# A change to a kernel

A Trainium2 kernel in raw Bass. Each change is traced through the code before it is run; then its result is given, and at the end why.

## The inputs

From the reference program:

~~~python
kernel_name = 'mk_early_fusion_d1_tok_img512_r4_da2f59'
~~~

The reference program's inputs, by name, type and shape:

~~~text
x: float32 [128, 3, 196, 196]
txt: float32 [128, 128, 128]
L0_tok_W: float32 [128, 588]
L0_tok_b: float32 [128]
L0_tok_token: float32 [1, 128]
L0_tok_pos: float32 [197, 128]
L0_attn_Wk: float32 [128, 32]
L0_attn_bk: float32 [32]
L0_attn_Wq: float32 [128, 32]
L0_attn_bq: float32 [32]
L0_attn_Wv: float32 [128, 128]
L0_attn_bv: float32 [128]
L0_attn_set_weights: float32 [4]
L0_attn_pos_freqs: float32 [8]
L0_attn_Wg: float32 [128, 128]
L0_attn_bg: float32 [128]
L0_attn_pos_weight: float32 [1]
L0_attn_Wo: float32 [128, 128]
L0_attn_bo: float32 [128]
L0_ffn_gate_w: float32 [64, 128]
L0_ffn_w1: float32 [64, 128, 64]
L0_ffn_w3: float32 [64, 128, 64]
L0_ffn_w2: float32 [64, 64, 128]
L0_ffn_sw1: float32 [128, 128]
L0_ffn_sw3: float32 [128, 128]
L0_ffn_sw2: float32 [128, 128]
~~~

## The kernel

This version passes the check below. Parts that the changes do not touch are left out, as marked.

~~~python
from contextlib import ExitStack
import numpy as np
import concourse.bass as bass
from concourse import mybir
F32 = mybir.dt.float32
BF16 = mybir.dt.bfloat16
I32 = mybir.dt.int32
U32 = mybir.dt.uint32
ALU = mybir.AluOpType
ACT = mybir.ActivationFunctionType
AX = mybir.AxisListType
B, C, H, G = 128, 3, 196, 14
P = H // G
D = 128
# ... lines 15 to 19 left out
E, TOPK, CAP, FH = 64, 2, 256, 64
PAIRS = B // 2
TILE = 128
TILES = [(0, TILE), (TILE, NIMG - TILE), (NIMG, NTXT)]
NT = len(TILES)
# ... lines 25 to 32 left out
W_COL, E_COL, P_COL, T_COL = D, D + 2, D + 4, D + 6
ROW = D + 7
SLOTS = E * CAP
TOKENS = B * L
SPARE = 4 * TILE
# ... lines 38 to 49 left out
for _n, _w in (("ident", 128), ("below", 128), ("mask", 2 * L), ("maskn", 2 * L), ("invn", L), ("iota", CAP),
               ("pos", L), ("tok", 2 * NT), ("sel", SETS), ("delta", 1), ("dpos", 1), ("dump", 8)):
# ... lines 52 to 54 left out
def constants():
# ... lines 56 to 65 left out
    q1 = np.arange(TILE, L)[None, :]
    m1 = (p + TILE <= q1) & (p < T1)
# ... lines 68 to 70 left out
    n = np.concatenate([invn[:, 0:L], invn[:, TILE:L], invn[:, NIMG:L]], 1)
# ... lines 72 to 74 left out
    put("iota", np.arange(CAP)[None, :])
# ... lines 76 to 80 left out
    put("dump", TOKENS + p + TILE * (np.arange(8)[None, :] % 4))
    return t
class Pair:
# ... lines 84 to 90 left out
    def runs(self):
        return self.j is not None or 0 <= self.c < PAIRS
# ... lines 93 to 96 left out
    def number(self):
        return self.c if self.j is None else self.twice + self.c
# ... lines 99 to 103 left out
TAIL0 = PAIRS - 4
def steps(eng, body, begin=0):
# ... lines 106 to 113 left out
    for k in range(TAIL0, PAIRS + SKEW):
        body(Pair(None, None, k))
def wait(eng, sem, pair, back=0):
    q = pair.back(back)
    if q.j is not None or 0 <= q.c < PAIRS:
        eng.wait_ge(sem, q.count())
def wait_dma(eng, sems, pair, each, back=0):
    q = pair.back(back)
    if q.j is not None or q.c >= 0:
        eng.wait_ge(sems[q.u], q.uses() * (16 * each))
class Experts:
    def __init__(self, j, m):
        self.j, self.m = j, m
    def number(self):
        return self.j * 4 + self.m
    def next(self):
        return Experts(self.j, self.m + 1)
    @property
    def u(self):
        return self.m % 2
    @property
    def load(self):
        return self.m % 4
    def fixed(self):
        return isinstance(self.j, int)
def expert_pairs(eng, body):
    turns = E // 8
    for m in range(4):
        body(Experts(0, m))
    with eng.Fori(1, turns - 1) as j:
        for m in range(4):
            body(Experts(j, m))
    for m in range(4):
        body(Experts(turns - 1, m))
def wait_expert(eng, sem, pair, back=0, each=1):
    n = pair.number() + (1 - back)
    if not pair.fixed() or n > 0:
        eng.wait_ge(sem, n * each)
def is_first(pair):
    return pair.fixed() and pair.number() == 0
def is_last(pair):
    return pair.fixed() and pair.number() == E // 2 - 1
def program(nc, t, out, slots_d):
    ctx = ExitStack()
    with ctx:
        def sb(name, shape, dt=F32):
            return ctx.enter_context(nc.sbuf_tensor(name, shape, dt))
        def sem(name):
            return ctx.enter_context(nc.semaphore(name))
        def sems(name):
            return [sem(f"{name}{u}") for u in range(2)]
        const = sb("const", [128, CW])
        def cst(name, p=128):
            a, b = CONST[name]
            return const[0:p, a:b]
        ident = cst("ident")
# ... lines 170 to 185 left out
        gate_raw = sb("gate_raw", [E, D])
        gate_t = sb("gate_t", [D, E])
# ... lines 188 to 201 left out
        neg_half = sb("neg_half", [128, 2 * NT])
# ... lines 203 to 206 left out
        h_t = sb("h_t", [D, 2, 2 * TILE])
# ... lines 208 to 242 left out
        lg_t = sb("lg_t", [2 * E, L])
        lg = sb("lg", [128, 2 * NT, E])
        top = sb("top", [128, 2 * NT, 8])
        topi = sb("topi", [128, 2 * NT, 8], U32)
        hot = sb("hot", [128, 2, 2 * NT, E], BF16)
        both = sb("both", [128, 2 * NT + 1, E], BF16)
        cnt = sb("cnt", [128, 2 * NT, E], BF16)
        picked = sb("picked", [128, 2, 2 * NT, E], BF16)
# ... lines 251 to 253 left out
        carry = sb("carry", [128, 2, E])
# ... lines 255 to 273 left out
        def part(*shape):
            n = int(np.prod(shape))
            a = flat_x[:, at[0]:at[0] + n]
            at[0] += n
            names = "abcd"[:len(shape)]
            return a.rearrange(f"p ({' '.join(names)}) -> p {' '.join(names)}", **dict(zip(names, shape)))
        spare = sb("spare", [128, 3])
        rows = part(4, 4, ROW)
        w13 = part(4, 2, 2 * FH)
        w2 = part(4, D)
        xe_t = part(2, 4 * TILE)
        ae = part(2, CAP)
        ge = part(2, CAP)
        ecur = sb("ecur", [128, 2, 4])
        esel = sb("esel", [128, 4])
# ... lines 289 to 309 stand in the diff
        s_late, s_wtok = sem("s_late"), sem("s_wtok")
        s_pre_v, s_pre_a, s_pre_p, s_pre_pe = sem("s_pre_v"), sem("s_pre_a"), sem("s_pre_p"), sem("s_pre_pe")
        s_setup = sem("s_setup")
        s_xin, s_txt, s_store, s_scat = sems("s_xin"), sems("s_txt"), sems("s_store"), sems("s_scat")
        s_spread = [sems(f"s_spread{n}") for n in range(COPIES)]
        names = """pe_tok pe_th pe_tx pe_k pe_q pe_v pe_g pe_sc pe_pf pe_pa pe_ta1 pe_ta pe_tx2 pe_f1 pe_lgt pe_f3 pe_lg pe_wo pe_o
            v_ht v_bnt v_st1 v_mm1 v_dd1 v_vs1 v_ve1 v_nb1 v_qn v_v v_ma v_mb v_w v_u v_tot v_hb v_hbo v_h2 v_st2 v_mm2 v_dd2
            v_vs2 v_ve2 v_nb2 v_su v_max v_lohi v_imax v_idx v_hot v_both v_cnt v_pick v_place v_over v_slot v_fin
            v_rlo v_sgl v_sg v_ssum v_sinv v_meta
# ... lines 319 to 329 stand in the diff
        N_LATE = 8 + 4 + 6 + 3
        colr = lambda n: t[n].rearrange("(h o) -> h o", o=1)
        row = lambda n, w: t[n].rearrange("(o h) -> o h", o=1).to_broadcast([128, w])
        @block.sync
        def _(sp):
            sp.dma_start(w_raw[:, :, :], t["L0_tok_W"].rearrange("h (a b) -> h a b", b=P)).then_inc(s_wload, 16)
            sp.dma_start(const[:, :], t["consts"]).then_inc(s_const, 16)
            sp.dma_start(pos_raw[:, 0, :], t["L0_tok_pos"][0:TILE, :]).then_inc(s_wload, 16)
            sp.dma_start(pos_raw[0:T1, 1, :], t["L0_tok_pos"][TILE:NIMG, :]).then_inc(s_wload, 16)
            sp.dma_start(tok_col[:, :], t["L0_tok_token"].rearrange("o h -> h o")).then_inc(s_wload, 16)
            sp.dma_start(b_col[:, :], t["L0_tok_b"].rearrange("(h o) -> h o", o=1)).then_inc(s_wload, 16)
# ... lines 341 to 354 left out
            def empty_slots(part):
                sp.wait_ge(s_pre_p, 3)
                init_v = slots_d.rearrange("(n i p) r -> n p i r", p=128, i=8)
                for n in range(part * SLOTS // (128 * 8 * 2), (part + 1) * SLOTS // (128 * 8 * 2)):
                    sp.dma_start(init_v[n], init_rows[:, :, :]).then_inc(s_init, 16)
                if part == 1:
                    sp.dma_start(out[TOKENS:TOKENS + SPARE, :].rearrange("(i p) d -> p i d", p=128), init_rows[:, 0:4, 0:D])\
                        .then_inc(s_init, 16)
            def load(q):
                n = q.number()
                for i in range(2):
                    one = t["x"][bass.ds(n * 2 + i, 1)] if q.j is not None else t["x"][2 * q.c + i:2 * q.c + i + 1]
                    for c in range(C):
                        src = one[:, c].rearrange("o (g r) w -> r (o g) w", r=P)
                        dst = raw[i * CP + c * P:i * CP + (c + 1) * P, q.u, :].rearrange("r (g w) -> r g w", w=H)
                        sp.dma_start(dst, src).then_inc(s_xin[q.u], 16)
            def text(q):
# ... lines 372 to 374 left out
                n = q.number()
                txt = t["txt"][bass.ds(n * 2, 2)] if q.j is not None else t["txt"][2 * q.c:2 * q.c + 2]
# ... lines 377 to 383 left out
            def store(q):
                sp.wait_ge(S["v_fin"], q.count())
                n = q.number()
                o = out[bass.ds(n * (2 * L), 2 * L), :] if q.j is not None else out[q.c * 2 * L:(q.c + 1) * 2 * L, :]
                o = o.rearrange("(s l) d -> l s d", s=2)
                f = fin[:, q.u, :, :].rearrange("p (s t) d -> p t s d", s=2)
                for i, (t0, nt) in enumerate(TILES):
                    sp.dma_start(o[t0:t0 + nt], f[0:nt, i]).then_inc(s_store[q.u], 16)
            def body(k):
                if k.back(-1).runs():
                    text(k.back(-1))
                if k.back(-3).runs():
# ... lines 396 to 398 left out
                    load(k.back(-3))
                if k.back(3).runs():
                    store(k.back(3))
                if k.back(-2).runs():
                    wait(sp, S["pe_tok"], k.back(-2), 2)
                    spread(k.back(-2), 0)
                    spread(k.back(-2), 2)
                    spread(k.back(-2), 1)
                if first(k.back(-2)):
                    late_loads()
                for part in range(2):
# ... lines 410 to 431 stand in the diff
            g = nc.gpsimd
            g.memset(neg_half[:, :], -0.5)
            g.memset(freq[:, :], 0.0).then_inc(s_pre_p, 1)
            g.memset(init_rows[:, :, 0:E_COL], 0.0).then_inc(s_pre_p, 1)
            g.memset(init_rows[:, :, E_COL:P_COL], -1.0)
            g.memset(init_rows[:, :, P_COL:T_COL], 0.0)
            pool.wait_ge(s_const, 16)
            g.tensor_copy(init_rows[:, :, T_COL], cst("dump")).then_inc(s_pre_p, 1)
            pool.wait_ge(s_pre_p, 3)
            def rstd(ve, rs, q, s_ve, s_rs):
                wait(pool, s_ve, q)
                g.tensor_tensor(out=rs[:, q.u], in0=ve[:, q.u], in1=neg_half[:, :], op=ALU.pow).then_inc(s_rs, 1)
            def scatter(q, s):
                for i, (t0, nt) in enumerate(TILES):
                    for r in range(TOPK):
                        g.indirect_dma_start(
                            out=slots_d, out_offset=bass.IndirectOffsetOnAxis(
                                ap=slot[0:nt, q.u, r, s * NT + i:s * NT + i + 1], axis=0),
                            in_=xs[0:nt, q.u, s * NT + i, :], in_offset=None, bounds_check=SLOTS - 1,
                            oob_is_err=False).then_inc(s_scat[q.u], 16)
            def body(k):
# ... lines 453 to 456 left out
                if k.back(3).runs():
                    wait(pool, S["v_slot"], k, 3)
                    wait(pool, S["v_meta"], k, 3)
                    if first(k.back(3)):
                        pool.wait_ge(s_init, 16 * (SLOTS // 1024 + 1))
                    wait(pool, S["p_go"], k, 4)
                    g.tensor_tensor(out=spare[:, 2:3], in0=neg_half[:, 0:1], in1=neg_half[:, 1:2], op=ALU.add)\
                        .then_inc(S["p_go"], 1)
                    for s in range(2):
                        scatter(k.back(3), s)
            steps(pool, body)
            for u in range(2):
# ... lines 469 to 487 stand in the diff
            def turn_columns(q, n):
                b0, nb = CHUNKS[n]
                wait_dma(act, s_xin, q, 2 * C)
                wait_dma(act, s_spread[n], q, 2, 1)
                a.activation(cols[:, b0:b0 + nb, :],
                             raw[:, q.u, :].rearrange("p (t b) -> p b t", b=P)[:, b0:b0 + nb, :], ACT.Copy)\
                    .then_inc(S[f"a_d{n}"], 1)
            act.wait_ge(s_pre_p, 1)
            for i in range(2):
                act.dma_start(freq[i * 32:i * 32 + PLANES, :], colr("L0_attn_pos_freqs")).then_inc(s_small, 16)
# ... lines 498 to 516 left out
            def normal_2(z):
                act.wait_ge(S["v_nb2"], z.count())
                wait_dma(act, s_scat, z, 4 * NT, 2)
# ... lines 520 to 549 left out
            def logit_rows(z):
                act.wait_ge(S["pe_lg"], z.count())
                wait(act, S["v_imax"], z, 1)
                a.activation(lg[:, :, :].rearrange("p (s t) e -> p t s e", s=2),
                             bank[:, 5, 0:2 * NT * E].rearrange("p (t s e) -> p t s e", s=2, e=E), ACT.Copy).then_inc(S["a_lg"], 1)
# ... lines 555 to 561 left out
            def distance(k):
# ... lines 563 to 565 left out
                a.activation(ph_a[:, :, :], ph_t[:, :, :], ACT.Abs, bias=cst("delta")).then_inc(S["a_abs"], 1)
# ... lines 567 to 615 left out
            def expert(q):
                wait_expert(act, X["e_tr"], q)
                wait_expert(act, X["e_z"], q, 2)
                a.activation(xe_t[:, q.u, :], bank[:, q.u, :], ACT.Copy).then_inc(X["e_xt"], 1)
                wait_expert(act, X["e_z"], q)
                wait_expert(act, X["e_g"], q, 2)
                a.activation(ae[:, q.u, :], bank[:, 2 + q.u, 0:CAP], ACT.Silu).then_inc(X["e_silu"], 1)
            expert_pairs(act, expert)
        @block.tensor
        def _(pe):
            mm = nc.tensor.matmul
# ... lines 627 to 632 left out
            tr(bank[:, 4, 0:TILE], pos_raw[:, 0, :], ident)
            tr(bank[:, 4, TILE:NIMG], pos_raw[0:T1, 1, :], ident[0:T1, 0:T1])
            tr(bank[:, 5, 0:E], gate_raw[:, :], ident[0:E, 0:E]).then_inc(s_pre_pe, 1)
            def position_products():
                pe.wait_ge(s_pre_a, 3)
                mm(bank[:, 2, 0:L], feat[:, 0:TILE], feat[:, :], start=True, stop=True)
                mm(bank[:, 3, 0:L - TILE], feat[:, TILE:2 * TILE], feat[:, TILE:L], start=True, stop=False,
                   skip_group_check=True)
                mm(bank[:, 3, L - TILE:L], feat[:, NIMG:L], feat[:, NIMG:L], start=False, stop=True,
                   skip_group_check=True).then_inc(s_pre_pe, 1)
                pe.wait_ge(s_setup, 1)
            def token(k):
# ... lines 645 to 649 left out
                for m in range(SHIFT):
                    r = slice(0, KROWS if m + (COPIES - 1) * SHIFT < P else KROWS - CP)
                    ins = mm(bank[:, 7, 0:2 * PATCHES], w_tok[r, m, :], xk[r, k.u, :, m, :],
                             start=(m == 0), stop=(m == SHIFT - 1))
                ins.then_inc(S["pe_tok"], 1)
            def gates(y):
# ... lines 656 to 658 left out
                for s in range(2):
                    ins = mm(bank[:, 5 + s, 0:L], wg[:, :], x_t[:, s, :], start=True, stop=True)
                ins.then_inc(S["pe_g"], 1)
            def token_rows(k):
                pe.wait_ge(S["v_ht"], k.count())
                for s in range(2):
                    for i in range(2):
                        ins = tr(bank[:, 7, (2 * s + i) * D:(2 * s + i + 1) * D], h_t[:, s, i * TILE:(i + 1) * TILE], ident)
                ins.then_inc(S["pe_th"], 1)
            def shared_out(w):
# ... lines 669 to 671 left out
                for s in range(2):
                    for i, (t0, _) in enumerate(TILES):
                        ins = mm(bank[:, 1 + s, i * D:(i + 1) * D], su[:, s, t0:t0 + TILE], sw2[:, :], start=True, stop=True)
                ins.then_inc(S["pe_o"], 1)
            def scores(y):
# ... lines 677 to 681 left out
                for i, (t0, _) in enumerate(TILES):
                    for s in range(2):
                        r = slice(64 * s, 64 * s + 64)
                        b = 6 - 2 * s
                        dst = (bank[:, b, 0:L], bank[:, b + 1, 0:L - TILE], bank[:, b + 1, L - TILE:L])[i]
                        ins = mm(dst, kq[r, y.u, 0, t0:t0 + TILE], qn[r, y.u, t0:L], start=(i < 2), stop=(i != 1),
                                 skip_group_check=True)
                ins.then_inc(S["pe_sc"], 1)
            def counts(w):
# ... lines 691 to 694 left out
                mm(bank[:, 0, 0:n * E], below[:, :], flat, start=True, stop=False)
                for i in range(2 * NT):
                    nt = TILES[i % NT][1]
                    src = both[0:nt, i:i + 1, :].to_broadcast([nt, n - 1 - i, E])
                    ins = mm(bank[:, 0, (i + 1) * E:n * E], ones[0:nt, :], src, start=False, stop=(i == 2 * NT - 1))
                ins.then_inc(S["pe_pf"], 1)
            def position_out(y):
# ... lines 702 to 704 left out
                for s in range(2):
                    for i, (t0, nt) in enumerate(TILES):
                        c0 = (0, L, L + L - TILE)[i]
                        ins = mm(bank[:, 2 + s, t0:L], v[0:nt, y.u, s, i, :], pos_a[0:nt, c0:c0 + L - t0],
                                 start=(i == 0), stop=(i == NT - 1))
                ins.then_inc(S["pe_pa"], 1)
            def phase_out(y, s):
                for i, (t0, nt) in enumerate(TILES):
                    c0 = (0, L, L + L - TILE)[i]
                    ins = mm(bank[:, s, t0:L], v[0:nt, y.u, s, i, :],
# ... lines 715 to 725 left out
            def transpose_2(z):
                pe.wait_ge(S["a_x2"], z.count())
                wait(pe, S["v_mb"], z, -1)
                for s in range(2):
                    for i, (t0, nt) in enumerate(TILES):
                        ins = tr(bank[:, 4 + s, t0:t0 + nt], xs[0:nt, z.u, s * NT + i, 0:D], ident[0:nt, 0:nt])
                ins.then_inc(S["pe_tx2"], 1)
            def shared_1(z):
                pe.wait_ge(S["a_x2t"], z.count())
                for s in (1, 0):
                    ins = mm(bank[:, 4 + s, 0:L], sw1[:, :], x2_t[:, s, :], start=True, stop=True)
                ins.then_inc(S["pe_f1"], 1)
            def logits(z):
                wait(pe, S["v_ma"], z, -1)
                for s in range(2):
                    ins = mm(bank[E * s:E * s + E, 7, 0:L], gate_t[:, :], x2_t[:, s, :], start=True, stop=True)
                ins.then_inc(S["pe_lgt"], 1)
            def shared_3a(z):
                wait(pe, S["v_ma"], z, -1)
                mm(bank[:, 6, 0:L], sw3[:, :], x2_t[:, 0, :], start=True, stop=True)
            def transpose_1(k):
                pe.wait_ge(S["a_xh"], k.count())
                wait(pe, S["v_u"], k, 1)
                for s in range(2):
                    for i, (t0, nt) in enumerate(TILES):
                        ins = tr(bank[:, s, t0:t0 + nt], xh[0:nt, s * NT + i, :], ident[0:nt, 0:nt])
                ins.then_inc(S["pe_tx"], 1)
            def shared_3b(z):
                pe.wait_ge(S["a_lgt"], z.count())
                mm(bank[:, 7, 0:L], sw3[:, :], x2_t[:, 1, :], start=True, stop=True).then_inc(S["pe_f3"], 1)
            def logit_rows(z):
                pe.wait_ge(S["a_lgt"], z.count())
                pe.wait_ge(S["a_sl"], z.count())
                for i, (t0, _) in enumerate(TILES):
                    ins = tr(bank[:, 5, i * TILE:(i + 1) * TILE], lg_t[:, t0:t0 + TILE], ident)
                ins.then_inc(S["pe_lg"], 1)
            def project(y):
                pe.wait_ge(S["v_tot"], y.count())
                for s in range(2):
                    for i, (t0, _) in enumerate(TILES):
                        ins = mm(bank[:, 2 + s, i * D:(i + 1) * D], tot[:, s, t0:t0 + TILE], wo[:, :], start=True, stop=True)
                ins.then_inc(S["pe_wo"], 1)
            def values(k):
                pe.wait_ge(S["a_xt"], k.count())
                for s in range(2):
                    for i, (t0, _) in enumerate(TILES):
                        ins = mm(bank[:, s, i * D:(i + 1) * D], x_t[:, s, t0:t0 + TILE], wv[:, :], start=True, stop=True)
                ins.then_inc(S["pe_v"], 1)
            def keys(k):
                wait(pe, S["a_lg"], k, 2)
                for s in range(2):
                    ins = mm(bank[64 * s:64 * s + 64, 5, 0:L], wk[:, :], x_t[:, s, :], start=True, stop=True)
                ins.then_inc(S["pe_k"], 1)
            def queries(k):
                wait(pe, S["v_su"], k, 2)
                for s in range(2):
                    ins = mm(bank[64 * s:64 * s + 64, 6, 0:L], wq[:, :], x_t[:, s, :], start=True, stop=True)
# ... lines 783 to 822 left out
            def turn(q):
                pe.wait_ge(e_load[q.load], (q.j + (q.m // 4 + 1)) * 64)
                wait_expert(pe, X["e_xt"], q, 2)
                for i in range(4):
                    ins = tr(bank[:, q.u, i * TILE:(i + 1) * TILE], rows[:, q.load, i, 0:D], ident)
                ins.then_inc(X["e_tr"], 1)
            def hidden(q):
                wait_expert(pe, X["e_xt"], q)
                wait_expert(pe, X["e_g"], q, 2)
                for i in range(2):
                    for e in range(2):
                        ins = mm(bank[64 * e:64 * e + 64, 2 + q.u, i * CAP:(i + 1) * CAP],
                                 w13[:, q.load, i, e * FH:(e + 1) * FH], xe_t[:, q.u, e * CAP:(e + 1) * CAP],
                                 start=True, stop=True)
                ins.then_inc(X["e_z"], 1)
# ... lines 838 to 844 stand in the diff
                        ins = mm(bank[:, 4 + 2 * e + q.u, i * D:(i + 1) * D], ge[r, q.u, i * TILE:(i + 1) * TILE],
                                 w2[r, q.load, :], start=True, stop=True)
                ins.then_inc(X["e_y0"], 1)
            def combine(q, back):
# ... lines 849 to 858 stand in the diff
                    turn(q)
                    hidden(q)
                if not is_last(q):
                    turn(q.next())
                if not is_first(q):
                    combine(q, 1)
                result(q)
                if not is_last(q):
                    hidden(q.next())
                else:
                    combine(q, 0)
            expert_pairs(pe, expert)
        @block.vector
        def _(dve):
            vv = nc.vector
            TS, TT, STT = vv.tensor_scalar, vv.tensor_tensor, vv.scalar_tensor_tensor
# ... lines 875 to 879 left out
            vv.memset(w_pad[:, SHIFT - 1, (COPIES - 1) * CP:KROWS], 0.0)
            vv.memset(h_t[:, :, NIMG:2 * TILE], 0.0)
            vv.memset(both[:, 2 * NT, :], 0.0)
            vv.memset(carry[:, 1, :], 0.0)
            vv.memset(ones[:, :], 1.0)
            vv.memset(half_pi[:, :], float(np.pi / 2))
            for i in range(4):
                vv.memset(ecur[:, 1, i:i + 1], float(i // 2 - 2))
            link(vv.memset(feat[:, :], 0.0))
            dve.wait_ge(s_wload, 16 * N_W)
            for n in range(COPIES):
                cols = min(SHIFT, P - n * SHIFT)
                ins = vv.tensor_copy(w_pad[:, 0:cols, n * CP:(n + 1) * CP],
# ... lines 893 to 896 left out
            vv.tensor_copy(below[:, :], cst("below"))
            TS(xs[:, 0, :, T_COL], cst("tok"), -4.0 * L, None, ALU.add)
            TS(xs[:, 1, :, T_COL], cst("tok"), -2.0 * L, None, ALU.add)
            l_row = cst("pos", 40)
            link(vv.reduce_max(wcol[:, 0:1], setw[:, :], AX.X))
            TS(setx[:, 0:SETS], setw[:, :], wcol[:, 0:1], None, ALU.subtract).then_inc(s_pre_v, 1)
            dve.wait_ge(s_pre_pe, 1)
            for m in range(SHIFT):
                ins = vv.tensor_copy(w_tok[:, m, :], bank[0:KROWS, m // 4, (m % 4) * D:(m % 4 + 1) * D])
            ins.then_inc(s_wtok, 1)
            link(TS(ph[:, 0, :], l_row, freq[:, :], TWO_PI, ALU.mult, ALU.mult))
            link(TS(ph[:, 1, :], ph[:, 0, :], float(1 / (2 * np.pi)), None, ALU.mult))
            link(TS(ph[:, 2, :], ph[:, 1, :], ROUND, None, ALU.add))
            link(TS(ph[:, 1, :], ph[:, 2, :], -ROUND, None, ALU.add))
            link(STT(ph[:, 2, :], ph[:, 1, :], -TP1, ph[:, 0, :], ALU.mult, ALU.add))
            link(STT(ph[:, 3, :], ph[:, 1, :], -TP2, ph[:, 2, :], ALU.mult, ALU.add))
            link(STT(ph[:, 2, :], ph[:, 1, :], -TP3, ph[:, 3, :], ALU.mult, ALU.add))
            link(TS(ph[:, 0, :], ph[:, 2, :], cst("dpos", 40), None, ALU.subtract))
            link(STT(ph[:, 3, :], ph[:, 0, :], -1.0, ph[:, 0, :], ALU.mult, ALU.max))
            link(TS(ph[:, 2, :], ph[:, 3, :], -1.0, float(np.pi / 2), ALU.mult, ALU.add))
            TS(ph[:, 1, :], ph[:, 2, :], -PI_LOW, PI_LOW, ALU.max, ALU.min).then_inc(s_pre_v, 1)
            dve.wait_ge(s_pre_a, 2)
            link(vv.reciprocal(wcol[:, 3:4], wcol[:, 1:2]))
            link(TS(setx[:, 2 * SETS:3 * SETS], setx[:, SETS:2 * SETS], wcol[:, 3:4], None, ALU.mult))
            link(TT(setx[:, 3 * SETS:4 * SETS], setx[:, 2 * SETS:3 * SETS], cst("sel"), ALU.mult))
            link(vv.reduce_sum(wcol[:, 4:5], setx[:, 3 * SETS:4 * SETS], AX.X))
            TS(wn[:, :], cst("invn"), wcol[:, 4:5], None, ALU.mult)
            link(TS(wcol[:, 5:6], wcol[:, 2:3], 1.0, None, ALU.add))
            link(vv.reciprocal(wcol[:, 6:7], wcol[:, 5:6]))
            dve.wait_ge(s_pre_pe, 2)
            TS(pos_t[:, 1:NIMG], bank[:, 4, 1:NIMG], b_col[:, :], None, ALU.add)
            for s in range(2):
                TS(h_t[:, s, 0:1], bank[:, 4, 0:1], tok_col[:, :], None, ALU.add)
            vv.tensor_copy(gate_t[:, :], bank[:, 5, 0:E])
            dve.wait_ge(s_late, 16 * N_LATE)
            TS(bg_half[:, :], bg_col[:, :], 0.5, None, ALU.mult)
            dve.wait_ge(s_pre_pe, 3)
            link(STT(pos_a[:, 0:L], bank[:, 2, 0:L], wcol[:, 6:7], cst("maskn")[:, 0:L], ALU.mult, ALU.mult))
            link(STT(pos_a[:, L:2 * L], bank[:, 3, 0:L], wcol[:, 6:7], cst("maskn")[:, L:2 * L], ALU.mult, ALU.mult))
            vv.memset(wcol[:, 7:8], 0.0).then_inc(s_setup, 1)
            stats = {"1": (st1, ms1, dm1, m21, dd1, vs1, ve1), "2": (st2, ms2, dm2, m22, dd2, vs2, ve2)}
            def moments(q, n):
# ... lines 939 to 941 left out
                TT(ms[:, q.u], st[:, q.u, :, mean[0]], st[:, q.u, :, mean[1]], ALU.add)
                TT(dm[:, :], st[:, q.u, :, mean[0]], st[:, q.u, :, mean[1]], ALU.subtract)
                TT(m2[:, :], st[:, q.u, :, square[0]], st[:, q.u, :, square[1]], ALU.add).then_inc(S["v_mm" + n], 1)
            def square(q, n):
                st, ms, dm, m2, dd, vs, ve = stats[n]
                wait(dve, S["v_mm" + n], q)
                TT(dd[:, :], dm[:, :], dm[:, :], ALU.mult).then_inc(S["v_dd" + n], 1)
            def total(q, n):
                st, ms, dm, m2, dd, vs, ve = stats[n]
                wait(dve, S["v_dd" + n], q)
                STT(vs[:, :], dd[:, :], D / 4.0, m2[:, :], ALU.mult, ALU.add).then_inc(S["v_vs" + n], 1)
            def scaled(q, n):
                st, ms, dm, m2, dd, vs, ve = stats[n]
                wait(dve, S["v_vs" + n], q)
                TS(ve[:, q.u], vs[:, :], 1.0 / D, LN_EPS, ALU.mult, ALU.add).then_inc(S["v_ve" + n], 1)
            def token_sum(k):
                dve.wait_ge(S["pe_tok"], k.count())
                wait(dve, S["pe_th"], k, 1)
                TT(h_t[:, :, 1:NIMG], bank[:, 7, 0:2 * PATCHES].rearrange("p (s t) -> p s t", s=2),
                   pos_t[:, 1:NIMG].rearrange("p (o t) -> p o t", o=1).to_broadcast([D, 2, PATCHES]), ALU.add)\
                    .then_inc(S["v_ht"], 1)
            def indices(w):
                dve.wait_ge(S["v_imax"], w.count())
                vv.tensor_copy(xs[:, w.u, :, E_COL:E_COL + 2], topi[:, :, 0:2]).then_inc(S["v_idx"], 1)
            def scaled_query(y):
                dve.wait_ge(S["a_sin"], y.count())
                wait(dve, S["pe_sc"], y, 2)
                TT(qn[:, y.u, :], kq[:, y.u, 1, :], wn[:, :], ALU.mult).then_inc(S["v_qn"], 1)
            def one_hot(w):
                dve.wait_ge(S["v_idx"], w.count())
                wait(dve, S["v_pick"], w, 1)
                for r in range(2):
                    ins = TT(hot[:, r, :, :], cst("iota")[:, 0:E].rearrange("p (o e) -> p o e", o=1).to_broadcast([128, 2 * NT, E]),
                             xs[:, w.u, :, E_COL + r:E_COL + r + 1].to_broadcast([128, 2 * NT, E]), ALU.is_equal)
                ins.then_inc(S["v_hot"], 1)
            def either(w):
                dve.wait_ge(S["v_hot"], w.count())
                wait(dve, S["pe_pf"], w, 1)
                TT(both[:, 0:2 * NT, :], hot[:, 0, :, :], hot[:, 1, :, :], ALU.add).then_inc(S["v_both"], 1)
            def image_stats(k):
                dve.wait_ge(S["a_h"], k.count())
                for i in (0, 1, NT, NT + 1):
                    ins = vv.bn_stats(st1[:, k.u, i, :], h[:, k.u, i // NT, i % NT, :])
                ins.then_inc(S["v_st1"], 1)
            def add_shared(w):
                dve.wait_ge(S["pe_o"], w.count())
                wait_dma(dve, s_store, w, NT, 2)
                TT(fin[:, w.u].rearrange("p (s t) d -> p s (t d)", s=2), bank[:, 1:3, 0:NT * D],
                   h2[:, w.u].rearrange("p (s t) d -> p s (t d)", s=2), ALU.add).then_inc(S["v_fin"], 1)
            def mask(y, s, done, used):
                dve.wait_ge(S["pe_sc"], y.count())
                wait(dve, S[used], y, 1)
                TT(a_t[:, s, :, :], bank[:, 6 - 2 * s:8 - 2 * s, 0:L],
                   cst("mask").rearrange("p (a l) -> p a l", a=2), ALU.mult).then_inc(S[done], 1)
            def bias_scale(q, ms, rs, nb, s_rs, s_nb):
                wait(dve, s_rs, q)
                STT(nb[:, q.u, :], ms[:, q.u, :], -0.5, rs[:, q.u, :], ALU.mult, ALU.mult).then_inc(s_nb, 1)
            def running(w):
                dve.wait_ge(S["pe_pf"], w.count())
                prev, now = carry[:, 1 - w.u, :], carry[:, w.u, :]
                TT(cnt[:, :, :], bank[:, 0, 0:2 * NT * E].rearrange("p (t e) -> p t e", e=E),
                   prev.rearrange("p (o e) -> p o e", o=1).to_broadcast([128, 2 * NT, E]), ALU.add)
                TT(now, bank[:, 0, 2 * NT * E:(2 * NT + 1) * E], prev, ALU.add).then_inc(S["v_cnt"], 1)
            def pick(w):
                dve.wait_ge(S["v_cnt"], w.count())
                for r in range(2):
                    ins = TT(picked[:, r, :, :], hot[:, r, :, :], cnt[:, :, :], ALU.mult)
                ins.then_inc(S["v_pick"], 1)
            def places(w):
                dve.wait_ge(S["v_pick"], w.count())
                vv.reduce_sum(xs[:, w.u, :, P_COL:P_COL + 2].rearrange("p t r -> p r t"),
                              picked[:, :, :, :], AX.X).then_inc(S["v_place"], 1)
            def over_full(w):
                dve.wait_ge(S["v_place"], w.count())
                place = xs[:, w.u, :, P_COL:P_COL + 2].rearrange("p t r -> p r t")
                expert = xs[:, w.u, :, E_COL:E_COL + 2].rearrange("p t r -> p r t")
                TS(over[:, :, :], place, CAP - 0.5, FAR, ALU.is_gt, ALU.mult)
                STT(slotf[:, :, :], expert, float(CAP), place, ALU.mult, ALU.add).then_inc(S["v_over"], 1)
            def slots(w):
                dve.wait_ge(S["v_over"], w.count())
                TT(slot[:, w.u, :, :], slotf[:, :, :], over[:, :, :], ALU.add).then_inc(S["v_slot"], 1)
            def text_stats(q):
                wait_dma(dve, s_txt, q, 1)
                for i in (2, NT + 2):
                    ins = vv.bn_stats(st1[:, q.u, i, :], h[:, q.u, i // NT, i % NT, :])
                ins.then_inc(S["v_bnt"], 1)
            def weigh_position(y):
                dve.wait_ge(S["pe_pa"], y.count())
                dve.wait_ge(S["a_g"], y.count())
                STT(gpos[:, :, :], gt[:, :, :], -1.0, bank[:, 2:4, 0:L], ALU.add, ALU.mult).then_inc(S["v_w"], 1)
            def weigh_sets(y):
                dve.wait_ge(S["pe_ta"], y.count())
                STT(gsets[:, :, :], gt[:, :, :], 1.0, bank[:, 0:2, 0:L], ALU.add, ALU.mult).then_inc(S["v_u"], 1)
            def mix(y):
# ... lines 1036 to 1038 left out
                TT(tot[:, :, :], gsets[:, :, :], gpos[:, :, :], ALU.subtract).then_inc(S["v_tot"], 1)
            def residual(k):
                dve.wait_ge(S["a_xh"], k.count())
                wait(dve, S["v_h2"], k, 2)
                TT(hbo[:, k.u], h[:, k.u].rearrange("p s t d -> p (s t) d"), xh[:, :, :], ALU.add).then_inc(S["v_hb"], 1)
            def residual_bias(k):
                dve.wait_ge(S["v_hb"], k.count())
                TT(hbo[:, k.u], hbo[:, k.u], bo_row[:, :].rearrange("p (o d) -> p o d", o=1).to_broadcast([128, 2 * NT, D]),
                   ALU.add).then_inc(S["v_hbo"], 1)
            def shared_product(z):
# ... lines 1049 to 1051 left out
                TT(su[:, :, :], sl[:, :, :], bank[:, 6:8, 0:L], ALU.mult).then_inc(S["v_su"], 1)
            def top_values(z):
                dve.wait_ge(S["a_lg"], z.count())
                wait_dma(dve, s_scat, z, 4 * NT, 2)
                TS(xs[:, z.u, :, T_COL], xs[:, z.u, :, T_COL], 4.0 * L, None, ALU.add)
                for i in range(2 * NT):
                    ins = vv.max(top[:, i, :], lg[:, i, :])
                ins.then_inc(S["v_max"], 1)
            def second_rows(y):
# ... lines 1061 to 1064 left out
                TT(h2[:, y.u].rearrange("p (s t) d -> p s (t d)", s=2), bank[:, 2:4, 0:NT * D],
                   hbo[:, y.u].rearrange("p (s t) d -> p s (t d)", s=2), ALU.add).then_inc(S["v_h2"], 1)
            def low_high(z):
# ... lines 1068 to 1070 left out
                TS(lo[:, :, :], top[:, :, 0:2], -1.0, None, ALU.min)
                TS(hi[:, :, :], top[:, :, 0:2], -1.0, None, ALU.max).then_inc(S["v_lohi"], 1)
            def second_stats(y):
                dve.wait_ge(S["v_h2"], y.count())
                for i in range(2 * NT):
                    ins = vv.bn_stats(st2[:, y.u, i, :], h2[:, y.u, i, :])
                ins.then_inc(S["v_st2"], 1)
            def top_indices(z):
                for i in range(2 * NT):
                    ins = vv.max_index(topi[:, i, :], top[:, i, :], lg[:, i, :])
                ins.then_inc(S["v_imax"], 1)
            def score_reciprocal(z):
                dve.wait_ge(S["a_small"], z.count())
                vv.reciprocal(rlo[:, :, :], lo[:, :, :]).then_inc(S["v_rlo"], 1)
            def score_low(z):
                dve.wait_ge(S["v_rlo"], z.count())
                STT(sgl[:, :, :], rlo[:, :, :], 0.5 / SIG_M1, slo[:, :, :], ALU.mult, ALU.mult).then_inc(S["v_sgl"], 1)
            def score(z):
                dve.wait_ge(S["v_sgl"], z.count())
                STT(sg[:, :, :], thi[:, :, :], 1.0, sgl[:, :, :], ALU.add, ALU.mult).then_inc(S["v_sg"], 1)
            def score_sum(z):
                dve.wait_ge(S["v_sg"], z.count())
                STT(ssum[:, :], sg[:, :, 0], 1e-20, sg[:, :, 1], ALU.add, ALU.add).then_inc(S["v_ssum"], 1)
            def score_inverse(z):
                dve.wait_ge(S["v_ssum"], z.count())
                vv.reciprocal(sinv[:, :], ssum[:, :]).then_inc(S["v_sinv"], 1)
            def gate_weights(z):
                dve.wait_ge(S["v_sinv"], z.count())
                for r in range(2):
                    ins = STT(xs[:, z.u, :, W_COL + r], sg[:, :, r], ROUTE, sinv[:, :], ALU.mult, ALU.mult)
                ins.then_inc(S["v_meta"], 1)
            def value_rows(k):
# ... lines 1103 to 1105 left out
                TT(v[:, k.u], bank[:, 0:2, 0:NT * D].rearrange("p s (t d) -> p s t d", d=D),
                   bv_row[:, :].rearrange("p (a b d) -> p a b d", a=1, b=1).to_broadcast([128, 2, NT, D]), ALU.add)\
                    .then_inc(S["v_v"], 1)
            def body(k):
# ... lines 1110 to 1174 left out
                    top_indices(z)
                if y.runs():
                    moments(y, "2")
                if z.runs():
                    score_reciprocal(z)
                    score_low(z)
                    score(z)
                    score_sum(z)
                    score_inverse(z)
                    gate_weights(z)
                if k.runs():
# ... lines 1186 to 1230 stand in the diff
                TT(ge[:, q.u, :], ae[:, q.u, :], bank[:, 2 + q.u, CAP:2 * CAP], ALU.mult).then_inc(X["e_g"], 1)
# ... lines 1232 to 1248 stand in the diff
                    gated(q)
# ... lines 1250 to 1261 stand in the diff
        'L0_attn_bg', 'L0_attn_pos_weight', 'L0_attn_Wo', 'L0_attn_bo', 'L0_ffn_gate_w', 'L0_ffn_w1', 'L0_ffn_w3',
        'L0_ffn_w2', 'L0_ffn_sw1', 'L0_ffn_sw3', 'L0_ffn_sw2']
def build(nc, arrays):
    t = {n: nc.dram_tensor(f"in_{n}", a.shape, F32, kind="ExternalInput").ap() for n, a in arrays.items()}
    out = nc.dram_tensor("out_rows", (TOKENS + SPARE, D), F32, kind="ExternalOutput").ap()
    slots_d = nc.dram_tensor("slot_rows", (SLOTS, ROW), F32, kind="Internal").ap()
    program(nc, t, out, slots_d)
def kernel(**inputs):
    import concourse.bacc as _bacc
    from concourse.bass_utils import run_bass_kernel_spmd as _run
    nc = _bacc.Bacc("TRN2", target_bir_lowering=False, num_devices=1)
# ... lines 1273 to 1277 left out
~~~

## The check

Each version is built for the chip and then run in the instruction-level simulator with its race detector on. The run must end, and the outputs must be finite and agree with the reference within bounds. A version can fail by a data race, a semaphore race, a deadlock, NaN or inf, wrong values, a read of memory that it has not written, or a refusal by the build. The simulator fills memory that was never written with NaN and refuses most reads of bytes that still belong to an earlier tile. The race detector takes semaphore waits and drains, with what follows from them, as order. Queue order serves between TensorE's matmuls and transposes, except in the row-tile case below; on another engine it does not order a compute instruction's write after an earlier compute instruction's read, whatever the distance. It also counts as data races, when nothing orders them, two engines on one PSUM bank and 32-partition quadrant, reads included; two matmuls from different row tiles of one tiling mode into one bank and quadrant; and two Pool instructions in which different Q7 cores both read or both write the same 16 partitions, the cores being counted from each operand's start partition. A wait on an engine's compute instruction covers its earlier compute instructions. Most reads of SBUF or PSUM bytes last written under another tensor's name are refused, padding included.

## Change 1, to the kernel above

~~~diff
--- before.py
+++ after.py
@@ -289,21 +289,21 @@
         ewd = sb("ewd", [128, 4])
         ewm = sb("ewm", [128, 4])
         ew = sb("ew", [128, 2, 4])
-        epd = sb("epd", [128, 2])
-        esum = sb("esum", [128, 2])
-        edif = sb("edif", [128, 2])
-        epm = sb("epm", [128, 2])
-        esame = sb("esame", [128, 2])
-        eplace = sb("eplace", [128, 2])
-        emate = sb("emate", [128, 2])
-        ekept = sb("ekept", [128, 2])
-        edump = sb("edump", [128, 2])
-        emove = sb("emove", [128, 2])
+        epd = sb("epd", [128, 4])
+        esum = sb("esum", [128, 4])
+        edif = sb("edif", [128, 4])
+        epm = sb("epm", [128, 4])
+        esame = sb("esame", [128, 4])
+        eplace = sb("eplace", [128, 4])
+        emate = sb("emate", [128, 4])
+        ekept = sb("ekept", [128, 4])
+        edump = sb("edump", [128, 4])
+        emove = sb("emove", [128, 4])
         etokf = sb("etokf", [128, 2, 4])
         etok = sb("etok", [128, 4, 4], I32)
         ye = part(4, 4, D)
-        mate = part(4, 2, CAP)
-        ysum = part(4, 2, D)
+        ysum = part(4, 4, D)
+        mate = sb("mate", [128, 4, 4, CAP])
         bank = ctx.enter_context(nc.psum_tensor("bank", [128, 8, 512], F32))
         s_const, s_wload, s_init, s_small = sem("s_const"), sem("s_wload"), sem("s_init"), sem("s_small")
         s_zero = sem("s_zero")
@@ -319,11 +319,11 @@
             a_d0 a_d1 a_d2 a_h a_xh a_xt a_thk a_thq a_abs a_sin a_g a_x2 a_x2t a_lgt a_sl a_lg a_small
             p_rs1 p_rs2 p_go""".split()
         S = {n: sem(n) for n in names}
-        enames = """e_tr e_xt e_z e_silu e_g e_y0 e_sel e_wd e_wm e_w e_cur e_spare e_yv e_comb e_sum
+        enames = """e_tr e_xt e_z e_silu e_g e_y0 e_sel e_wd e_wm e_w e_cur e_sparea e_spareb e_ya e_yb e_comb e_sum
             e_rows e_prep e_psum e_same e_pm e_place e_mate e_mt e_kept e_move e_tok""".split()
         X = {n: sem(n) for n in enames}
         e_load = [sem(f"e_load{i}") for i in range(4)]
-        e_add = sem("e_add")
+        e_add = sems("e_add")
         block = ctx.enter_context(nc.Block())
         N_W = 6
         N_SMALL = 4
@@ -410,22 +410,32 @@
                     if first(k.back(part + 1)):
                         empty_slots(part)
             steps(sp, body, -AHEAD)
-            for u in range(2):
-                sp.wait_ge(s_scat[u], 16 * 4 * NT * (PAIRS // 2))
-                sp.wait_ge(s_store[u], 16 * NT * (PAIRS // 2))
             rows_v = slots_d.rearrange("(a q p) r -> a p q r", p=128, q=4)
             w13_v = [t[n].rearrange("(a e) d h -> a d e h", e=2) for n in ("L0_ffn_w1", "L0_ffn_w3")]
             w2_v = t["L0_ffn_w2"].rearrange("(a e) h d -> a (e h) d", e=2)
-            def fetch(q):
+            def weights(q):
                 n, b = q.number(), q.load
                 wait_expert(sp, X["e_y0"], q, 4)
-                wait_expert(sp, X["e_prep"], q, 4)
                 one = lambda v: (v[n:n + 1] if q.fixed() else v[bass.ds(n, 1)])
-                sp.dma_start(rows[:, b, :, :], one(rows_v).rearrange("o p q r -> (o p) q r")).then_inc(e_load[b], 16)
                 for i in range(2):
                     sp.dma_start(w13[:, b, i, :].rearrange("p (e h) -> p e h", e=2),
                                  one(w13_v[i]).rearrange("o d e h -> (o d) e h")).then_inc(e_load[b], 16)
                 sp.dma_start(w2[:, b, :], one(w2_v).rearrange("o k d -> (o k) d")).then_inc(e_load[b], 16)
+            def fetch(q):
+                n, b = q.number(), q.load
+                wait_expert(sp, X["e_tr"], q, 4)
+                wait_expert(sp, X["e_prep"], q, 4)
+                wait_expert(sp, X["e_tok"], q, 4)
+                one = lambda v: (v[n:n + 1] if q.fixed() else v[bass.ds(n, 1)])
+                sp.dma_start(rows[:, b, :, :], one(rows_v).rearrange("o p q r -> (o p) q r")).then_inc(e_load[b], 16)
+                if not (q.fixed() and q.j == 0):
+                    weights(q)
+            sp.wait_ge(S["pe_tok"], PAIRS)
+            for m in range(4):
+                weights(Experts(0, m))
+            for u in range(2):
+                sp.wait_ge(s_scat[u], 16 * 4 * NT * (PAIRS // 2))
+                sp.wait_ge(s_store[u], 16 * NT * (PAIRS // 2))
             expert_pairs(sp, fetch)
         @block.gpsimd
         def _(pool):
@@ -469,19 +479,19 @@
                 pool.wait_ge(s_store[u], 16 * NT * (PAIRS // 2))
             last_row = pool.to_reg(TOKENS + SPARE - 1)
             def add(q):
-                wait_expert(pool, X["e_yv"], q)
-                wait_expert(pool, X["e_spare"], q, 1)
-                wait_expert(pool, e_add, q, 1, 64)
-                g.tensor_tensor(out=spare[:, 0:1], in0=neg_half[:, 0:1], in1=neg_half[:, 1:2], op=ALU.add)\
-                    .then_inc(X["e_spare"], 1)
-                for m in range(4):
-                    src = ysum[:, q.load, m, :] if m < 2 else ye[:, q.load, m, :]
-                    g.indirect_dma_start(
-                        out=out, out_offset=bass.IndirectOffsetOnAxis(ap=etok[:, q.load, m:m + 1], axis=0),
-                        in_=src, in_offset=None, bounds_check=last_row,
-                        compute_op=ALU.add).then_inc(e_add, 16)
+                for e, (ready, passed) in enumerate((("e_ya", "e_sparea"), ("e_yb", "e_spareb"))):
+                    wait_expert(pool, X[ready], q)
+                    wait_expert(pool, X[passed], q, 1)
+                    wait_expert(pool, e_add[e], q, 1, 32)
+                    g.tensor_tensor(out=spare[:, e:e + 1], in0=neg_half[:, 0:1], in1=neg_half[:, 1:2], op=ALU.add)                        .then_inc(X[passed], 1)
+                    for m in (2 * e, 2 * e + 1):
+                        g.indirect_dma_start(
+                            out=out, out_offset=bass.IndirectOffsetOnAxis(ap=etok[:, q.load, m:m + 1], axis=0),
+                            in_=ysum[:, q.load, m, :], in_offset=None, bounds_check=last_row,
+                            compute_op=ALU.add).then_inc(e_add[e], 16)
             expert_pairs(pool, add)
-            pool.wait_ge(e_add, (E // 2) * 64)
+            for e in range(2):
+                pool.wait_ge(e_add[e], (E // 2) * 32)
         @block.scalar
         def _(act):
             a = nc.scalar
@@ -838,7 +848,8 @@
             def result(q):
                 wait_expert(pe, X["e_g"], q)
                 wait_expert(pe, X["e_tok"], q, 2)
-                wait_expert(pe, X["e_yv"], q, 2)
+                wait_expert(pe, X["e_ya"], q, 2)
+                wait_expert(pe, X["e_yb"], q, 2)
                 for i in range(2):
                     for e in range(2):
                         r = slice(64 * e, 64 * e + 64)
@@ -849,10 +860,14 @@
                 u, b = (q.m - back) % 2, (q.m - back) % 4
                 wait_expert(pe, X["e_mt"], q, back)
                 wait_expert(pe, X["e_tok"], q, back)
-                for i in range(2):
-                    for m in range(2):
-                        ins = mm(bank[:, 4 + u, CAP + i * D:CAP + (i + 1) * D], mate[:, b, m, i * TILE:(i + 1) * TILE],
-                                 ye[:, b, 2 + m, :], start=(m == 0), stop=(m == 1))
+                wait_expert(pe, X["e_yb"], q, back + 2)
+                wait_expert(pe, X["e_ya"], q, back + 1)
+                last = is_last(q) and back == 0
+                for e, to in ((0, 6 + u), (1, 4 + (1 - u)))[0:1 if last else 2]:
+                    for i in range(2):
+                        for m in (2 * e, 2 * e + 1):
+                            ins = mm(bank[:, to, CAP + i * D:CAP + (i + 1) * D], mate[:, b, m, i * TILE:(i + 1) * TILE],
+                                     ye[:, b, m, :], start=(m == 2 * e), stop=(m == 2 * e + 1))
                 ins.then_inc(X["e_comb"], 1)
             def expert(q):
                 if is_first(q):
@@ -1186,45 +1201,42 @@
                     value_rows(k)
             steps(dve, body, -1)
             def prepare(q):
-                odd = slice(2, 4)
-                col = lambda c, t: rows[:, q.load, t, c]
-                every = slice(0, 4)
+                col = lambda c: rows[:, q.load, :, c]
                 u = q.u
                 dve.wait_ge(e_load[q.load], (q.j + (q.m // 4 + 1)) * 64)
                 wait_expert(dve, X["e_prep"], q, 1)
                 TS(ecur[:, u, :], ecur[:, 1 - u, :], 2.0, None, ALU.add).then_inc(X["e_cur"], 1)
-                TT(ewd[:, :], col(W_COL, every), col(W_COL + 1, every), ALU.subtract).then_inc(X["e_wd"], 1)
-                TT(epd[:, :], col(P_COL + 1, odd), col(P_COL, odd), ALU.subtract)
-                TT(esum[:, :], col(E_COL, odd), col(E_COL + 1, odd), ALU.add).then_inc(X["e_sum"], 1)
+                TT(esum[:, :], col(E_COL), col(E_COL + 1), ALU.add).then_inc(X["e_sum"], 1)
+                TT(ewd[:, :], col(W_COL), col(W_COL + 1), ALU.subtract).then_inc(X["e_wd"], 1)
+                TT(epd[:, :], col(P_COL + 1), col(P_COL), ALU.subtract)
                 wait_expert(dve, X["e_cur"], q)
-                TT(esel[:, :], col(E_COL, every), ecur[:, u, :], ALU.is_equal).then_inc(X["e_sel"], 1)
+                TT(esel[:, :], col(E_COL), ecur[:, u, :], ALU.is_equal).then_inc(X["e_sel"], 1)
                 wait_expert(dve, X["e_sum"], q)
-                STT(edif[:, :], ecur[:, u, odd], -2.0, esum[:, :], ALU.mult, ALU.add).then_inc(X["e_psum"], 1)
+                STT(edif[:, :], ecur[:, u, :], -2.0, esum[:, :], ALU.mult, ALU.add).then_inc(X["e_psum"], 1)
                 wait_expert(dve, X["e_wd"], q)
                 wait_expert(dve, X["e_sel"], q)
+                TT(epm[:, :], esel[:, :], epd[:, :], ALU.mult).then_inc(X["e_pm"], 1)
                 TT(ewm[:, :], esel[:, :], ewd[:, :], ALU.mult).then_inc(X["e_wm"], 1)
-                TT(epm[:, :], esel[:, odd], epd[:, :], ALU.mult).then_inc(X["e_pm"], 1)
                 wait_expert(dve, X["e_psum"], q)
-                TS(esame[:, :], edif[:, :], -1.0, -1000.0, ALU.is_equal, ALU.mult).then_inc(X["e_same"], 1)
+                TS(esame[:, :], edif[:, :], 1.0, -1000.0, ALU.is_equal, ALU.mult).then_inc(X["e_same"], 1)
+                wait_expert(dve, X["e_pm"], q)
+                TT(eplace[:, :], epm[:, :], col(P_COL), ALU.add).then_inc(X["e_place"], 1)
                 wait_expert(dve, X["e_wm"], q)
-                TT(ew[:, u, :], ewm[:, :], col(W_COL + 1, every), ALU.add).then_inc(X["e_w"], 1)
-                wait_expert(dve, X["e_pm"], q)
-                TT(eplace[:, :], epm[:, :], col(P_COL, odd), ALU.add).then_inc(X["e_place"], 1)
-                TT(edump[:, :], cst("dump")[:, odd], col(T_COL, odd), ALU.subtract)
+                TT(ew[:, u, :], ewm[:, :], col(W_COL + 1), ALU.add).then_inc(X["e_w"], 1)
+                TT(edump[:, :], cst("dump")[:, 0:4], col(T_COL), ALU.subtract)
                 wait_expert(dve, X["e_place"], q)
                 wait_expert(dve, X["e_same"], q)
                 STT(emate[:, :], eplace[:, :], 1000.0, esame[:, :], ALU.add, ALU.add).then_inc(X["e_mate"], 1)
-                vv.tensor_copy(etokf[:, u, 0:2], col(T_COL, slice(0, 2)))
                 wait_expert(dve, X["e_mate"], q)
                 TS(ekept[:, :], emate[:, :], CAP - 0.5, None, ALU.is_lt).then_inc(X["e_kept"], 1)
                 wait_expert(dve, X["e_comb"], q, 4)
-                for i in range(2):
+                for i in range(4):
                     ins = TS(mate[:, q.load, i, :], cst("iota"), emate[:, i:i + 1], None, ALU.is_equal)
                 ins.then_inc(X["e_mt"], 1)
                 wait_expert(dve, X["e_kept"], q)
                 TT(emove[:, :], ekept[:, :], edump[:, :], ALU.mult).then_inc(X["e_move"], 1)
                 wait_expert(dve, X["e_move"], q)
-                TT(etokf[:, u, odd], emove[:, :], col(T_COL, odd), ALU.add).then_inc(X["e_prep"], 1)
+                TT(etokf[:, u, :], emove[:, :], col(T_COL), ALU.add).then_inc(X["e_prep"], 1)
             def gated(q):
                 wait_expert(dve, X["e_silu"], q)
                 wait_expert(dve, X["e_y0"], q, 2)
@@ -1232,17 +1244,26 @@
             def weighted(q):
                 wait_expert(dve, X["e_w"], q)
                 wait_expert(dve, X["e_y0"], q)
-                wait_expert(dve, e_add, q, 4, 64)
+                wait_expert(dve, e_add[0], q, 4, 32)
+                wait_expert(dve, e_add[1], q, 4, 32)
                 for i in range(4):
                     TS(ye[:, q.load, i, :], bank[:, 4 + 2 * (i // 2) + q.u, (i % 2) * D:(i % 2 + 1) * D],
                        ew[:, q.u, i:i + 1], None, ALU.mult)
                 wait_expert(dve, X["e_prep"], q)
                 vv.tensor_copy(etok[:, q.load, :], etokf[:, q.u, :]).then_inc(X["e_tok"], 1)
-            def finish(q, back):
+            def finish_even(q):
+                wait_expert(dve, X["e_tok"], q)
+                if is_first(q):
+                    vv.tensor_copy(ysum[:, q.load, 0:2, :], ye[:, q.load, 0:2, :]).then_inc(X["e_ya"], 1)
+                    return
+                wait_expert(dve, X["e_comb"], q, 1)
+                TT(ysum[:, q.load, 0:2, :], bank[:, 4 + q.u, CAP:CAP + 2 * D].rearrange("p (i d) -> p i d", d=D),
+                   ye[:, q.load, 0:2, :], ALU.add).then_inc(X["e_ya"], 1)
+            def finish_odd(q, back):
                 u, b = (q.m - back) % 2, (q.m - back) % 4
                 wait_expert(dve, X["e_comb"], q, back)
-                TT(ysum[:, b, :, :], bank[:, 4 + u, CAP:CAP + 2 * D].rearrange("p (i d) -> p i d", d=D),
-                   ye[:, b, 0:2, :], ALU.add).then_inc(X["e_yv"], 1)
+                TT(ysum[:, b, 2:4, :], bank[:, 6 + u, CAP:CAP + 2 * D].rearrange("p (i d) -> p i d", d=D),
+                   ye[:, b, 2:4, :], ALU.add).then_inc(X["e_yb"], 1)
             def expert(q):
                 if is_first(q):
                     prepare(q)
@@ -1250,12 +1271,13 @@
                 if not is_last(q):
                     prepare(q.next())
                 if not is_first(q):
-                    finish(q, 1)
+                    finish_odd(q, 1)
                 if not is_last(q):
                     gated(q.next())
                 weighted(q)
+                finish_even(q)
                 if is_last(q):
-                    finish(q, 0)
+                    finish_odd(q, 0)
             expert_pairs(dve, expert)
 _INS = ['x', 'txt', 'L0_tok_W', 'L0_tok_b', 'L0_tok_token', 'L0_tok_pos', 'L0_attn_Wk', 'L0_attn_bk', 'L0_attn_Wq',
         'L0_attn_bq', 'L0_attn_Wv', 'L0_attn_bv', 'L0_attn_set_weights', 'L0_attn_pos_freqs', 'L0_attn_Wg',
~~~

### Trace

1. The diff, hunk by hunk.
   - Tensors: ten small tiles grow from `[128, 2]` to `[128, 4]`. `ysum` becomes `part(4, 4, D)`. `mate` leaves the `part` area for its own `[128, 4, 4, CAP]`.
   - Semaphores: `e_spare`, `e_yv` and `e_add` are each split in two.
   - SP: `weights` is separated from `fetch`. The first four weight loads move ahead of the `s_scat`/`s_store` waits, behind `pe_tok`.
   - Pool: two add groups, even and odd, each of two DMAs.
   - PE: `result` has new waits; `combine` writes banks `6 + u` and `4 + (1 - u)`.
   - DVE: `prepare` works on four columns and the mate test goes from -1 to +1. `finish` splits into `finish_even` and `finish_odd`.

2. Space and names. `mate` adds 4*4*256*4 = 16384 bytes per partition and the small tiles add 80. In the `part` area, 3072 floats (`mate` 2048, `ysum` 1024) become 2048, so the area shrinks. The whole total cannot be formed because the declarations are left out. The semaphores grow by three. `e_sum` is still in `enames`, and `prepare` still increments it. All four `mate[:, q.load, i, :]` are written before `e_mt`, which PE awaits.

3. Early weights: do they overwrite live bytes of the first phase? `sp.wait_ge(S["pe_tok"], PAIRS)` means every token product is complete, hence every `raw`, `cols` and `xk` value feeding them was consumed (`a_d` to spread to `xk` to PE). Which tensor `flat_x` views is left out. The printed lines show no later reader.

4. Load counts. For `Experts(0, m)`, `weights` adds 48 to `e_load[m]`; its `e_y0` wait has n = m - 3 <= 0 and is skipped. `fetch` adds 16 and skips `weights`, giving the 64 that `turn` and `prepare` await. For expert 4, `fetch` awaits `e_tr`, `e_prep` and `e_tok` at 1. `turn(0)` had already seen the full 64, so no new increment can fill an old wait. `weights` awaits `e_y0` of expert 0; `hidden`, reading `w13`, precedes it on PE. The last round, j = 7, is fixed but not 0, so it loads its weights.

5. Mate algebra. Tiles 0 and 1 hold an even expert and tiles 2 and 3 an odd one. `edif` is the expert sum minus 2e, so +1 means the other expert is e + 1. Such a row is kept for the mate when the place in e + 1 is below 255.5, and its token is moved to the dump row. An even row goes to the odd expert of the same pair; an odd row goes to the next pair's even expert. Empty rows have sum -2, never 2e + 1. For expert 63 no e + 1 exists, so skipping e = 1 in the last combine loses nothing.

6. Order inside `prepare`. `epd` precedes `esel` on DVE, so the `e_sel` wait covers it for `epm`. `edump` precedes `emate` and `ekept`, so `e_kept` covers it for `emove`. Single-buffered tiles are rewritten only after `wait_expert(dve, X["e_prep"], q, 1)`. `etokf[:, u]` and `ew[:, u]` are rewritten two experts later. Was the read in `weighted` waited for? `finish_even` opens with the `e_tok` wait, before that later `prepare`. Closed.

7. `combine(q, 1)` by hand. At q = 1: u = 0, banks 6 and 5, `e_mt` >= 1, `e_tok` >= 1, the others skipped. At q = 5: u = 0, b = 0, banks 6 and 5, `e_yb` >= 3 (odd 0 to 2), `e_ya` >= 4 (even 0 to 3), `e_tok` >= 5. The earlier readers are odd 2 on bank 6, even 3 on bank 5, weighted 4 on banks 4 and 6, and weighted 3 on 5 and 7; all are covered. Meanwhile `finish_even(4)` may read bank 4, which this combine leaves alone. At the end, `combine(31, 0)` uses bank 7 with `e_yb` >= 30, `e_ya` >= 31 and `e_tok` >= 32.

8. `result(5)` writes banks 5 and 7 and awaits `e_yb` >= 4 and `e_ya` >= 4. Odd 3 on bank 7 and even 3 on bank 5 are done. `finish_odd(5, 1)` concurrently reads bank 6, which PE next writes in `result(6)`, after `e_yb` >= 5. `finish_even(5)` reads bank 5, which PE next writes in `combine(7)`, after `e_ya` >= 6. No pair meets in a bank.

9. `result(5)` writes bank 5 columns 0 to 255 after combine has put columns 256 to 511 there. Is the sum lost? The Trainium skill's PSUM page says that `first_mm` clears bits, not data, and the combine group is already closed. The combine uses all 128 rows and `result` uses 64-row tiles, so they are not two row tiles of one tiling mode; the bytes are disjoint too. Between the result's own row tiles, the banks differ.

10. DVE buffers. `ye[:, q.load]` is rewritten after `e_add` of q - 4 on both semaphores, which follows both finishes; `prepare(q)` awaited `e_comb` of q - 4 for PE's reads. `ysum` halves and `etok` follow the same waits. `finish_odd` reads `ye` after `e_comb`, itself after `e_tok`.

11. Adds to `out`. Can two unordered adds hit one row? Even and odd of one pair: a shared token was moved to the dump in the even one. Odd q and even q + 1: moved likewise. Even q before odd q + 1: the pool awaited `e_add[0]` for q before even q + 1. Odd q before even q + 2: awaited at odd q + 1. Dump rows differ by m, and empty rows use the same column, i mod 4. When e + 1 overflows, its row does not exist and e keeps its token. The DMA page's warning about accumulating DMAs in flight on the same bytes is met. Each semaphore has only one group's 32 in flight.

12. Deadlock. `combine(q)` needs DVE step q - 1; `finish_odd(q, 1)` needs `combine(q)`; `gated(q + 1)` needs `hidden(q + 1)`, which follows `result(q)`, itself needing only step q - 1. `weighted(q)` then finds `e_y0`. `e_comb`, `e_ya` and `e_yb` each reach 32. No cycle.

13. No fault follows from the printed lines. The riskiest access is the odd-to-next-even partial in bank `4 + (1 - u)`, closed by `wait_expert(pe, X["e_ya"], q, back + 1)`. What remains open is the left-out `flat_x` layout and the 16 KiB growth. The forecast is a pass.

Verdict before the run: it passes the check (chance of passing: 77 in 100).

### Result

The version passed the check. It also gave the right result on a Trainium2 chip.

## Why change 1 passed

A near version failed with a semaphore race:

~~~text
SemaphoreRace: Pool (I-1235) waits for semaphore $238 e_add >= 32, which can be met by Pool (I-1228) (incremented it to 16), Pool (I-1229) (incremented it to 32) and also by Pool (I-1231) (incremented it to 48), Pool (I-1232) (incremented it to 64): on hardware the wait may pass after either.
~~~

From that version to this one:

~~~diff
--- before.py
+++ after.py
@@ -320,9 +320,9 @@
             p_rs1 p_rs2 p_go""".split()
         S = {n: sem(n) for n in names}
-        enames = """e_tr e_xt e_z e_silu e_g e_y0 e_sel e_wd e_wm e_w e_cur e_ya e_yb e_comb e_sum
+        enames = """e_tr e_xt e_z e_silu e_g e_y0 e_sel e_wd e_wm e_w e_cur e_sparea e_spareb e_ya e_yb e_comb e_sum
             e_rows e_prep e_psum e_same e_pm e_place e_mate e_mt e_kept e_move e_tok""".split()
         X = {n: sem(n) for n in enames}
         e_load = [sem(f"e_load{i}") for i in range(4)]
-        e_add = sem("e_add")
+        e_add = sems("e_add")
         block = ctx.enter_context(nc.Block())
         N_W = 6
@@ -480,16 +480,17 @@
             last_row = pool.to_reg(TOKENS + SPARE - 1)
             def add(q):
-                n = q.number()
-                for e, ready in enumerate(("e_ya", "e_yb")):
+                for e, (ready, passed) in enumerate((("e_ya", "e_sparea"), ("e_yb", "e_spareb"))):
                     wait_expert(pool, X[ready], q)
-                    if not is_first(q):
-                        pool.wait_ge(e_add, n * 64 - 32 * (1 - e))
+                    wait_expert(pool, X[passed], q, 1)
+                    wait_expert(pool, e_add[e], q, 1, 32)
+                    g.tensor_tensor(out=spare[:, e:e + 1], in0=neg_half[:, 0:1], in1=neg_half[:, 1:2], op=ALU.add)                        .then_inc(X[passed], 1)
                     for m in (2 * e, 2 * e + 1):
                         g.indirect_dma_start(
                             out=out, out_offset=bass.IndirectOffsetOnAxis(ap=etok[:, q.load, m:m + 1], axis=0),
                             in_=ysum[:, q.load, m, :], in_offset=None, bounds_check=last_row,
-                            compute_op=ALU.add).then_inc(e_add, 16)
+                            compute_op=ALU.add).then_inc(e_add[e], 16)
             expert_pairs(pool, add)
-            pool.wait_ge(e_add, (E // 2) * 64)
+            for e in range(2):
+                pool.wait_ge(e_add[e], (E // 2) * 32)
         @block.scalar
         def _(act):
@@ -1244,5 +1245,6 @@
                 wait_expert(dve, X["e_w"], q)
                 wait_expert(dve, X["e_y0"], q)
-                wait_expert(dve, e_add, q, 4, 64)
+                wait_expert(dve, e_add[0], q, 4, 32)
+                wait_expert(dve, e_add[1], q, 4, 32)
                 for i in range(4):
                     TS(ye[:, q.load, i, :], bank[:, 4 + 2 * (i // 2) + q.u, (i % 2) * D:(i % 2 + 1) * D],
~~~

The easiest break is on Pool: even and odd adds stay in flight together, and each group must wait only for its own predecessor.

In the near version one `e_add` took `.then_inc(e_add, 16)` from both. Expert pair 0 skips both waits, so its even and odd DMAs, four increments of 16, can all be in flight. Pair 1's even group then waits at 1 * 64 - 32 = 32. The message says I-1228 and I-1229, likely the even DMAs, can meet that, and so can I-1231 and I-1232, likely the odd ones.

Here `e_add = sems("e_add")` and `.then_inc(e_add[e], 16)` separate the counts. `wait_expert(pool, e_add[e], q, 1, 32)` at pair 1 asks for 32, and pair 0's two DMAs of that parity are the only increments issued by then. The next increments come after the wait, so `wait_expert(dve, e_add[0], q, 4, 32)` and its `e_add[1]` twin are unambiguous too.

The deciding rule is in the message, and the Trainium skill's DMA page agrees: DMAs in flight on one semaphore can fill each other's count. That page also says accumulates overlapping on the same bytes lose additions; no chip run of the near version is shown.

The trace in hindsight. The forecast was right. Step 11 decided it: "Each semaphore has only one group's 32 in flight", with waits of 32 * (q + 1) placing even q before odd q + 1 and odd q before even q + 2. It asserts this without quoting the wait or running pair 1. Step 13 ranked a PSUM bank above it, though the near version broke on the semaphore. The added Pool `g.tensor_tensor` on `spare` was never traced: its columns differ by `e`, and `wait_expert(pool, X[passed], q, 1)` orders each rewrite. Step 3 rested on the left-out `flat_x` layout and step 2 on an unknown space total; the pass settles both for this build.

To carry over. When one stream of DMAs is split into two groups that may be in flight together, check for each wait whether the other group's increments on the same semaphore could supply its count. Run the first pair by hand, where the waits are skipped.
